# A change to a kernel

A Trainium2 kernel in raw Bass. Each change is traced through the code before it is run; then its result is given, and at the end why.

## The inputs

From the reference program:

~~~python
kernel_name = 'mk_flamingo_gated_d1_seqx_r4_f5b802'
~~~

The reference program's inputs, by name, type and shape:

~~~text
x: float32 [4, 512, 512]
ctx_512: float32 [4, 512, 128]
g_xattn: float32 [1]
g_ffn: float32 [1]
L0_xattn_Wq: float32 [128, 128]
L0_xattn_Wk: float32 [128, 128]
L0_xattn_gamma_raw: float32 []
L0_ffn_gate_w: float32 [8, 512]
L0_ffn_w1: float32 [8, 1024, 512]
L0_ffn_w2: float32 [8, 512, 1024]
L0_ffn_w3: float32 [8, 1024, 512]
~~~

## The kernel

This version passes the check below. Parts that the changes do not touch are left out, as marked.

~~~python
from contextlib import ExitStack
import concourse.bass as bass
from concourse import mybir
F32 = mybir.dt.float32
F32R = mybir.dt.float32r
BF16 = mybir.dt.bfloat16
F16 = mybir.dt.float16
I8 = mybir.dt.int8
I32 = mybir.dt.int32
U32 = mybir.dt.uint32
ALU = mybir.AluOpType
ACT = mybir.ActivationFunctionType
AX = mybir.AxisListType
P = 128
B, N, D = 4, 512, 512
TOKENS = B * N
TB = N // P
TILES = B * TB
HALF = TILES // 2
KTH = int(N * 0.3)
SIM_SCALE = 1.0 / (32.0 ** 0.5 * 4.0)
# ... lines 22 to 25 left out
COLS = 512
# ... lines 27 to 32 left out
META, TOKEN, SCALE, SHIFT = D, D + E, D + E + 1, D + E + 2
ROW = D + E + 3
GROUPS, OPS, OPW = 3, 4, 1024
SEARCH = 4
ON_VECTOR = 3
WINDOW = 8
AIM = KTH - (WINDOW + 1) / 2
NEWTON = 180.5
BIG = 3.0e38
# ... lines 42 to 47 stand in the diff
    found_x = found[P:P + TOKENS, 0:D].rearrange("(b i p) d -> b p i d", p=P, i=TB)
    found_meta = found[P:P + TOKENS, D:ROW].rearrange("(q i p) d -> q p i d", p=P, i=PAIR)
    x_tiles = x.rearrange("(b i p) d -> b p i d", p=P, i=TB)
    out_tiles = out[0:TOKENS, :].rearrange("(b i p) d -> b p i d", p=P, i=TB)
    w_groups = weights.rearrange("e p (q n) -> e q p n", q=GROUPS)
    stack = ExitStack()
    with stack:
        def sb(name, shape, dt=F32, on=stack):
            return on.enter_context(nc.sbuf_tensor(name, shape, dt))
        def sem(name):
            return stack.enter_context(nc.semaphore(name))
        raw = sb("raw", [P, GROUPS, OPS * OPW])
# ... lines 60 to 73 left out
        part1 = ExitStack()
        front = sb("front", [P, TILES * N + 4096 + WORK_END], F32, part1)
        S = front[:, 0:TILES * N].rearrange("p (t n) -> p t n", n=N)
        work = front[:, TILES * N:TILES * N + 4096 + WORK_END]
        xb = sb("xb", [P, B, TB, D], F32, part1)
        scratch = sb("scratch", [P, SCRATCH], F32, part1)
# ... lines 80 to 82 left out
        gate_c = sb("gate_c", [P, DC, E], F32, part1)
        row_sum = sb("row_sum", [P, TILES], F32, part1)
        minus_mean = sb("minus_mean", [P, B, TB], F32, part1)
        spread = sb("spread", [P, TILES], F32, part1)
        gap = sb("gap", [P, PAIR], F32, part1)
# ... lines 88 to 93 stand in the diff
        small = sb("small", [P, 16], F32, part1)
        sim_mv = sb("sim_mv", [P, TILES, 2], F32, part1)
        sim_sd = sb("sim_sd", [P, TILES], F32, part1)
        half_pow = sb("half_pow", [P, TILES], F32, part1)
        rsqrt_pow = sb("rsqrt_pow", [P, TB], F32, part1)
        low = sb("low", [P, TILES, 2], F32, part1)
        high = sb("high", [P, TILES, 2], F32, part1)
        probe = [sb(f"probe{k}", [P, TILES, 2], F32, part1) for k in range(2)]
        slope = sb("slope", [P, TILES], F32, part1)
        inv = sb("inv", [P, HALF], F32, part1)
        act_sum = sb("act_sum", [P, TILES], F32, part1)
        is_low = sb("is_low", [P, HALF, 2], I32, part1)
        is_high = sb("is_high", [P, HALF, 2], I32, part1)
        in_window = sb("in_window", [P, TILES], I32, part1)
        span = sb("span", [P, HALF, 2], F32, part1)
        frac = sb("frac", [P, HALF], F32, part1)
        count = sb("count", [P, TILES], F32, part1)
        top8 = sb("top8", [P, TILES, 8], F32, part1)
        rank8 = sb("rank8", [P, TILES, 8], F32, part1)
        pick = sb("pick", [P, TILES, 8], F32, part1)
        thr = sb("thr", [P, TILES], F32, part1)
# ... lines 115 to 118 left out
        ln_mv = sb("ln_mv", [P, B, TB, 2], F32, part1)
        ln_v = sb("ln_v", [P, 2, B, TB], F32, part1)
        ln_r = sb("ln_r", [P, 2, B, TB], F32, part1)
        ln_m = sb("ln_m", [P, 2, B, TB], F32, part1)
        ln_s = sb("ln_s", [P, B, TB], F32, part1)
        ln_o = sb("ln_o", [P, 2, B, TB], F32, part1)
        score, place = top8[:, 0:PAIR, :], top8[:, PAIR:2 * PAIR, :]
# ... lines 126 to 134 left out
        before = sb("before", [P, 3, E], BF16, part1)
# ... lines 136 to 144 left out
        meta = sb("meta", [P, B, TB, ROW - D], F32, part1)
        from_one = sb("from_one", [P, 2 * P], F16, part1)
        columns = sb("columns", [P, PLACES], F16, part1)
        number_h = sb("number_h", [P, TILES], F16, part1)
        number = sb("number", [P, TILES], F32, part1)
# ... lines 150 to 171 left out
        w_lo.append(w2_lo)
        ctx_sb = work[:, 0:2048].rearrange("p (b n) -> p b n", b=B)
        base_score = wk[:, :].rearrange("p (t e) -> p t e", e=E)
        wqk = scratch[:, 0:P]
        ones = scratch[:, P:2 * P]
# ... lines 177 to 197 stand in the diff
        even = [S[:, TB * k:TB * (k + 1), :] for k in (0, 1, 2, 1)]
        bank = [stack.enter_context(nc.psum_tensor(f"bank{k}", [P, COLS], F32)) for k in range(8)]
        GATE, UP, Y_BANK, X_BANK = (0, 2), (1, 3), 7, 6
        H_BANK = (4, 5)
        X_FIRST = 0
        base_ps = bank[7][:, 256:256 + TILES * E].rearrange("p (t e) -> p t e", e=E)
        gate_ps = bank[6][:, 64:64 + E]
        settled_ps = bank[6][0:1, 64:65]
        scores_ps = [bank[k][:, 128:128 + PAIR * E].rearrange("p (i e) -> p i e", e=E) for k in (7, 5)]
        rank_ps = [bank[k][:, 0:PAIR * E].rearrange("p (i e) -> p i e", e=E) for k in (7, 5)]
        early_ps = bank[7][:, PAIR * E:PAIR * E + 1]
        total_ps = bank[5][:, PAIR * E:PAIR * E + E]
        early_row_ps = bank[7][:, 96:98]
        turned_ps = [bank[k][0:E, :] for k in (4, 6, 4, 6)]
        rows_ps = bank[6][:, 0:PLACES]
        wqk_in, gate_in, gain_in_s = sem("wqk_in"), sem("gate_in"), sem("gain_in_s")
        ctx_in = [sem(f"ctx_in{b}") for b in range(B)]
        x_in = [sem(f"x_in{b}") for b in range(B)]
        xT_in = [sem(f"xT_in{b}") for b in range(B)]
        raw_in = [sem(f"raw_in{q}") for q in range(GROUPS)]
        raw_in_0 = [sem(f"raw_in_0_{q}") for q in range(GROUPS)]
        hi_in = [sem(f"hi_in{q}") for q in range(2)]
        consts = sem("consts")
        wqk_mm, wqk_set = sem("wqk_mm"), sem("wqk_set")
        qk_mm, qk_out, sim_mm, sim_out = sem("qk_mm"), sem("qk_out"), sem("sim_mm"), sem("sim_out")
        sim_moments, sd_set = sem("sim_moments"), sem("sd_set")
# ... lines 224 to 230 stand in the diff
        ln1_set, ln2_set, pads_in, blank_in = sem("ln1_set"), sem("ln2_set"), sem("pads_in"), sem("blank_in")
        sig_set, A_set, AA_mm, x1_set = sem("sig_set"), sem("A_set"), sem("AA_mm"), sem("x1_set")
        x1_stored = [sem(f"x1_stored{b}") for b in range(B)]
        x1_found, meta_found = [sem(f"x1_found{b}") for b in range(B)], [sem(f"meta_found{q}") for q in range(2)]
        scores_mm, meta_set = sem("scores_mm"), sem("meta_set")
        turned_mm, turned_out = sem("turned_mm"), sem("turned_out")
        gate_sums, gate_set, base_mm, base_out, even_out = sem("gate_sums"), sem("gate_set"), sem("base_mm"), sem("base_out"), sem("even_out")
        ones_set, mean_set, spread_set = sem("ones_set"), sem("mean_set"), sem("spread_set")
        lead_set, share_set, mask_set, rank_mm = sem("lead_set"), sem("share_set"), sem("mask_set"), sem("rank_mm")
        place_set, slot_set, column_set, rows_mm = sem("place_set"), sem("slot_set"), sem("column_set"), sem("rows_mm")
        early_hot_set, early_row_mm, early_row_set = sem("early_hot_set"), sem("early_row_mm"), sem("early_row_set")
        table_set, pool_step = sem("table_set"), sem("pool_step")
        hi_set = [sem(f"hi_set{q}") for q in range(GROUPS)]
        lo_set = [sem(f"lo_set{q}") for q in range(GROUPS)]
        xtile_free, y_out = sem("xtile_free"), sem("y_out")
        xtile_in, xn_set, xT_mm, xhi_set, xT_set = sem("xtile_in"), sem("xn_set"), sem("xT_mm"), sem("xhi_set"), sem("xT_set")
        gate_mm, piece_done = [sem("gate_mm0"), sem("gate_mm1")], [sem(f"piece_done{q}") for q in range(GROUPS)]
        silu_set, h_set = [sem("silu_set0"), sem("silu_set1")], [sem("h_set0"), sem("h_set1")]
        hT_mm, hhi_set = [sem("hT_mm0"), sem("hT_mm1")], [sem("hhi_set0"), sem("hhi_set1")]
        hT_set = [sem("hT_set0"), sem("hT_set1")]
        y_set, y_added = sem("y_set"), sem("y_added")
# ... lines 252 to 259 left out
        def _(sp):
            sp.dma_start(wq[:, :], wq_rows).then_inc(wqk_in, 16)
            sp.dma_start(wk[:, :], wk_rows).then_inc(wqk_in, 16)
            for b in range(B):
                sp.dma_start(ctx_sb[:, b, :], ctxT[:, b, :]).then_inc(ctx_in[b], 16)
            sp.dma_start(gate_w[:, :, :], gateT).then_inc(gate_in, 16)
            for b in range(B):
                sp.dma_start(xb[:, b, :, :], x_tiles[b]).then_inc(x_in[b], 16)
            def load_xT(b):
                sp.dma_start(xT_in_raw[b % 2], xT[b]).then_inc(xT_in[b], 16)
            load_xT(0)
            load_xT(1)
            sp.dma_start(raw[:, 0, :], w_groups[0, 0]).then_inc(raw_in_0[0], 16)
            sp.wait_ge(consts, 1)
            sp.dma_start(found[P + PAIR * P:P + TOKENS, :].rearrange("(i p) d -> p i d", p=P),
                         pad.unsqueeze(1).to_broadcast([P, PAIR, ROW])).then_inc(blank_in, 16)
            for b in range(2, B):
                sp.wait_ge(base_mm, b - 1)
# ... lines 278 to 284 stand in the diff
                if b >= 2:
                    sp.wait_ge(blank_in, 16)
                sp.dma_start(found_x[b], xb[:, b, :, :]).then_inc(x1_found[b], 16)
                sp.dma_start(out_tiles[b], xb[:, b, :, :]).then_inc(x1_stored[b], 16)
            def store_meta(q):
                sp.wait_ge(meta_set, q + 1)
                sp.dma_start(found_meta[q], meta[:, 2 * q:2 * q + 2, :, :].rearrange("p b i n -> p (b i) n")).then_inc(meta_found[q], 16)
# ... lines 292 to 297 left out
            def next_weights(e):
                for q in range(GROUPS):
                    sp.wait_ge(lo_set[q], OPS * e + OPS)
                    sp.dma_start(raw[:, q, :], w_groups[bass.ds(e + 1, 1), q, :, :].squeeze(0)).then_inc(raw_in[q], 16)
            next_weights(0)
            with sp.Fori(1, E - 1) as e:
                next_weights(e)
        @block.gpsimd
        def _(pool):
            nc.gpsimd.memset(half_pow[:, :], 0.5)
            nc.gpsimd.memset(rsqrt_pow[:, :], -0.5)
            nc.gpsimd.memset(ident[:, :], 0.0)
            nc.gpsimd.memset(no_shift[:, :], 0)
# ... lines 311 to 316 stand in the diff
            nc.gpsimd.iota(rank8[:, :, :], [[0, TILES], [1, 8]], 1, 0, allow_small_or_imprecise_dtypes=True)
            nc.gpsimd.iota(expert_no[:, :], [[1, E]], 0, 0, allow_small_or_imprecise_dtypes=True)
            nc.gpsimd.iota(region_row[:, :, :], [[0, PAIR], [REGION, E]], 0, 0, allow_small_or_imprecise_dtypes=True)
            nc.gpsimd.iota(token_i, [[P, TILES]], 0, 1)
            nc.gpsimd.iota(from_one[:, :], [[1, 2 * P]], 1, 0, allow_small_or_imprecise_dtypes=True)
            nc.gpsimd.iota(columns[:, :], [[1, PLACES]], 0, 0, allow_small_or_imprecise_dtypes=True)
            nc.gpsimd.iota(number_h[:, :], [[P, TILES]], 1, 1, allow_small_or_imprecise_dtypes=True)
            nc.gpsimd.iota(number[:, :], [[P, TILES]], 1, 1, allow_small_or_imprecise_dtypes=True)
            nc.gpsimd.iota(pad_row[:, :], [[0, 1]], 1 - P, 1, allow_small_or_imprecise_dtypes=True)
            nc.gpsimd.memset(least[:, :], 1.0)
            nc.gpsimd.memset(zero[:, :], 0.0)
# ... lines 328 to 333 stand in the diff
            nc.gpsimd.memset(least[:, 0:1], float(WRITTEN + 1))
            pool.drain()
            nc.gpsimd.memset(small[:, 0:1], 0.0).then_inc(consts, 1)
            pool.wait_ge(consts, 1)
            pool.dma_start(out[TOKENS:TOKENS + P, :], pad[:, 0:D]).then_inc(y_added, 16)
            pool.dma_start(found[0:P, :], pad).then_inc(pads_in, 16)
            for half in range(2):
                ts = slice(half * HALF, (half + 1) * HALF)
# ... lines 342 to 350 left out
            def base_scales(b):
                pool.wait_ge(ln1_stats, b + 1)
                then(nc.gpsimd.tensor_scalar(ln_v[:, 0, b, :], ln_mv[:, b, :, 1], EPS, 1.0, ALU.add, ALU.mult))
                then(nc.gpsimd.tensor_tensor(ln_r[:, 0, b, :], ln_v[:, 0, b, :], rsqrt_pow[:, :], ALU.pow))
                then(nc.gpsimd.tensor_tensor(ln_m[:, 0, b, :], ln_r[:, 0, b, :], ln_mv[:, b, :, 0], ALU.mult))
                nc.gpsimd.tensor_scalar(ln_s[:, b, :], ln_r[:, 0, b, :], c1, 1.0, ALU.mult, ALU.add)
                nc.gpsimd.tensor_scalar(ln_o[:, 0, b, :], ln_m[:, 0, b, :], neg_c1, 1.0, ALU.mult, ALU.mult).then_inc(ln1_set, 1)
            def row_scales(b):
                pool.wait_ge(spread_set, b + 1)
                then(nc.gpsimd.tensor_scalar(ln_v[:, 1, b, :], spread[:, TB * b:TB * (b + 1)], 1.0 / D, EPS, ALU.mult, ALU.add))
                then(nc.gpsimd.tensor_tensor(meta[:, b, :, SCALE - D], ln_v[:, 1, b, :], rsqrt_pow[:, :], ALU.pow))
                nc.gpsimd.tensor_tensor(meta[:, b, :, SHIFT - D], meta[:, b, :, SCALE - D], minus_mean[:, b, :], ALU.mult).then_inc(ln2_set, 1)
            def columns_of(q):
                pool.wait_ge(place_set, q + 1)
                for m in range(PICKS):
                    last = nc.gpsimd.tensor_scalar(in_column[q][:, m, :], columns[:, :], column[:, q, m // 2, m % 2:m % 2 + 1], 1.0,
                                                   ALU.is_equal, ALU.mult)
                last.then_inc(column_set, 1)
            def gather(at):
                nc.gpsimd.indirect_dma_start(
                    xtile[:, :], None, found, bass.IndirectOffsetOnAxis(ap=at, axis=0),
# ... lines 372 to 374 left out
            for b in range(B):
                base_scales(b)
                pool.drain()
                for i in range(TB):
                    nc.gpsimd.tensor_scalar(xb[:, b, i, :], xb[:, b, i, :], ln_s[:, b, i:i + 1],
                                            ln_o[:, 0, b, i:i + 1], ALU.mult, ALU.add).then_inc(base_set, 1)
            row_scales(0)
            row_scales(1)
            pool.wait_ge(pads_in, 16)
            pool.wait_ge(blank_in, 16)
# ... lines 385 to 392 left out
            pool.wait_ge(y_added, 16)
            for b in range(B):
                pool.wait_ge(x1_stored[b], 16)
            def add_y(g, and_next_x=True):
                pool.wait_ge(y_set, g + 1)
                nc.gpsimd.tensor_tensor(y_row[:, :], token_out[:, :], no_shift[:, :], ALU.add)
# ... lines 399 to 401 left out
                nc.gpsimd.indirect_dma_start(
                    out, bass.IndirectOffsetOnAxis(ap=y_row[:, 0:1], axis=0), y[:, :], None,
                    bounds_check=TOKENS + P - 1, oob_is_err=True, compute_op=ALU.add,
                ).then_inc(y_added, 16)
# ... lines 406 to 408 left out
            for b in range(2, B):
# ... lines 410 to 422 left out
            pool.wait_ge(y_added, end * 16 + 16)
            pool.wait_ge(xtile_in, end * 16 + 32)
        @block.tensor
        def _(pe):
            pe.wait_ge(wqk_in, 32)
            nc.tensor.matmul(bank[7][:, 0:P], wq[:, :], wk[:, :], start=True, stop=True).then_inc(wqk_mm, 1)
            def project(b):
                pe.wait_ge(ctx_in[b], 16)
                nc.tensor.matmul(bank[4 + b % 2][:, :], wqk[:, :], ctx_sb[:, b, :], start=True, stop=True).then_inc(qk_mm, 1)
            pe.wait_ge(wqk_set, 1)
            project(0)
            project(1)
            for b in range(B):
                pe.wait_ge(qk_out, b + 1)
# ... lines 437 to 443 stand in the diff
            pe.wait_ge(ones_set, 1)
            for c in range(DC):
                last = nc.tensor.matmul(gate_ps, ones, gate_w[:, c, :], start=(c == 0), stop=(c == DC - 1))
            last.then_inc(gate_sums, 1)
# ... lines 448 to 451 left out
                        last = nc.tensor.matmul(base_ps[:, TB * b + i, :], xT_in_raw[b % 2][:, c, i * P:(i + 1) * P], gate_c[:, c, :],
                                                start=(c == 0), stop=(c == DC - 1))
                last.then_inc(base_mm, 1)
            pe.wait_ge(consts, 1)
# ... lines 456 to 467 stand in the diff
                        pe.wait_ge(even_out, TB * (b - 1) + i + 1)
                    for j in range(TB):
                        nc.tensor.matmul(bank[i][:, j * P:(j + 1) * P], At[:, j, i * P:(i + 1) * P],
                                         ident[:, :], start=(j == 0), stop=False, is_transpose=True)
                    nc.tensor.matmul(bank[i][:, :], ident[:, :], At[:, i, :], start=False, stop=True).then_inc(AA_mm, 1)
# ... lines 473 to 485 left out
            def ranks(q):
                pe.wait_ge(mask_set, q + 1)
                nc.tensor.matmul(rank_ps[q], upper[:, :], mask[:, :, :], start=True, stop=False)
                for j in range(PAIR - 1):
                    nc.tensor.matmul(rank_ps[q][:, j + 1:, :], ones_b[:, :], mask[:, j:j + 1, :].to_broadcast([P, PAIR - 1 - j, E]),
                                     start=False, stop=False)
                nc.tensor.matmul(rank_ps[q], ones_b[:, :], before[:, q:q + 1, :].to_broadcast([P, PAIR, E]), start=False, stop=True)
                if q == 0:
                    last = nc.tensor.matmul(early_ps, ones_b[:, :], before[:, 1, 0:1], start=True, stop=True)
                else:
                    last = nc.tensor.matmul(total_ps, ones_b[:, :], before[:, 2, :], start=True, stop=True)
# ... lines 497 to 515 left out
            def transpose_x(n, into=X_BANK):
                pe.wait_ge(xn_set, n)
                for c in range(DC):
                    last = nc.tensor.transpose(bank[into][:, c * P:(c + 1) * P], xtile[:, c * P:(c + 1) * P], ident[:, :])
                last.then_inc(xT_mm, 1)
            def first_layer(s, which, c):
                into = (GATE if which == 0 else UP)[s]
                cols = slice(which * COLS, (which + 1) * COLS)
                last = three(bank[into][:, :], xT_hi[:, c, :], xT_lo[:, c, :], w_hi[s][:, c, cols], w_lo[s][:, c, cols],
# ... lines 525 to 528 left out
            def transpose_h(s):
                for c in range(DC):
                    last = nc.tensor.transpose(bank[H_BANK[s]][:, c * P:(c + 1) * P], h[:, s, c * P:(c + 1) * P], ident[:, :])
                last.then_inc(hT_mm[s], 1)
            def second_layer(chunks):
                for k in chunks:
                    s, cols = k // DC, slice(k % DC * P, (k % DC + 1) * P)
                    w_cols = slice(k % 2 * COLS, (k % 2 + 1) * COLS)
                    last = three(bank[Y_BANK][:, :], hT_hi[:, s, cols], hT_lo[:, s, cols], w_hi[2][:, k // 2, w_cols],
# ... lines 538 to 640 left out
        def _(act):
            act.dma_start(gain_in[:, :], gains.partition_broadcast(P)).then_inc(gain_in_s, 16)
            nc.scalar.preload_act_table(ACT.Sigmoid)
            act.wait_ge(gain_in_s, 16)
            nc.scalar.activation(tanh_x, gain_in[:, 0:1], ACT.Tanh)
            nc.scalar.activation(gamma, gain_in[:, 1:2], ACT.Sigmoid)
            nc.scalar.activation(tanh_f, gain_in[:, 2:3], ACT.Tanh).then_inc(gains_act, 1)
            act.wait_ge(wqk_mm, 1)
# ... lines 649 to 657 stand in the diff
                    nc.scalar.activation(S[:, b * TB + i, :], bank[i][:, :], ACT.Copy).then_inc(sim_out, 1)
            def count(half, k):
                act.wait_ge(probe_set[half], k + 1)
                for n in range(ON_VECTOR, HALF):
                    t = half * HALF + n
                    last = nc.scalar.activation(signs[half * (HALF - ON_VECTOR) + n - ON_VECTOR], S[:, t, :], ACT.Sign,
                                                bias=probe[k % 2][:, t, 0:1], scale=-1.0, accum_out=act_sum[:, t:t + 1])
# ... lines 665 to 670 left out
            projected(3)
            similar(2)
            similar(3)
            count(0, 0)
            for k in range(SEARCH):
# ... lines 676 to 692 stand in the diff
                    act.wait_ge(x1_set, 2 * TB)
                for i in tiles:
                    act.wait_ge(AA_mm, TB * b + i + 1)
                    nc.scalar.activation(even[b][:, i, :], bank[i][:, :], ACT.Copy, scale=c2).then_inc(even_out, 1)
            def spreads(b):
# ... lines 698 to 700 left out
                for i in range(TB):
                    t = TB * b + i
                    last = nc.scalar.activation(squares[b // 2][:, i, :], xb[:, b, i, :], ACT.Square, bias=minus_mean[:, b, i:i + 1],
                                                scale=1.0, accum_out=spread[:, t:t + 1])
                last.then_inc(spread_set, 1)
            def shares(q):
                act.wait_ge(lead_set, q + 1)
                nc.scalar.activation(share[:, :, :], lead[:, :, :], ACT.Sigmoid).then_inc(share_set, 1)
            def normal_x(n):
                act.wait_ge(xtile_in, n * 16)
                nc.scalar.activation(xtile[:, 0:D], xtile[:, 0:D], ACT.Identity, bias=xtile[:, SHIFT:SHIFT + 1],
                                     scale=xtile[:, SCALE:SCALE + 1]).then_inc(xn_set, 1)
            def x_high(n, of=X_BANK):
# ... lines 714 to 729 stand in the diff
            even_rows(0)
            sigmoids(2)
            even_rows(1)
            sigmoids(3)
            turned_scores(0)
# ... lines 735 to 748 left out
            act.wait_ge(spread_set, B)
            act.wait_ge(scores_mm, B)
# ... lines 751 to 754 left out
            def silu(s, nth):
                act.wait_ge(gate_mm[s], nth)
                nc.scalar.activation(act_g[:, s, :], bank[GATE[s]][:, :], ACT.Silu).then_inc(silu_set[s], 1)
            def h_high(s, nth):
                act.wait_ge(hT_mm[s], nth)
                nc.scalar.activation(hT_hi[:, s, :], bank[H_BANK[s]][:, :], ACT.Copy).then_inc(hhi_set[s], 1)
# ... lines 761 to 769 left out
            def fresh_high(q, j, done):
                act.wait_ge(piece_done[q], done[j])
                split_high(q, [j])
            with act.Fori(0, E) as e:
                change = entry(act, 2, e, 0, 1 << 20)
                arrived = act.snap(e * 16 + 16)
                with blocks(act, e) as g:
                    nth = act.snap(g + 1)
                    with act.If(g == change):
                        done = [act.snap(g * OPS + j + 1) for j in range(OPS)]
                        act.wait_ge(raw_in[0], arrived)
                        fresh_high(0, 0, done)
                        fresh_high(0, 1, done)
                        fresh_high(0, 2, done)
                        silu(0, nth)
                        normal_x(nth + 1)
                        fresh_high(0, 3, done)
                        act.wait_ge(raw_in[1], arrived)
                        fresh_high(1, 0, done)
                        fresh_high(1, 1, done)
                        silu(1, nth)
                        h_high(0, nth)
                        fresh_high(1, 2, done)
                        x_high(nth + 1)
                        h_high(1, nth)
                        fresh_high(1, 3, done)
                        act.wait_ge(raw_in[2], arrived)
                        for j in range(OPS):
                            fresh_high(2, j, done)
# ... lines 799 to 807 left out
        def _(dve):
            V = nc.vector
            def row_moments(b, tiles):
                for i in tiles:
# ... lines 812 to 822 left out
            def sim_rows(b):
                for i in range(TB):
                    dve.wait_ge(sim_out, TB * b + i + 1)
# ... lines 826 to 832 left out
            V.memset(high[:, :, 1], 58.9)
            def first_probes(half):
                ts = slice(half * HALF, (half + 1) * HALF)
                dve.wait_ge(sd_set, half + 1)
                V.scalar_tensor_tensor(probe[0][:, ts, 0], sim_sd[:, ts], 0.5, sim_mv[:, ts, 0], ALU.mult, ALU.add).then_inc(probe_set[half], 1)
                V.scalar_tensor_tensor(low[:, ts, 0], sim_sd[:, ts], -0.2, sim_mv[:, ts, 0], ALU.mult, ALU.add)
                V.scalar_tensor_tensor(high[:, ts, 0], sim_sd[:, ts], 1.2, sim_mv[:, ts, 0], ALU.mult, ALU.add)
                V.tensor_scalar(slope[:, ts], sim_sd[:, ts], 1.0 / NEWTON, None, ALU.mult)
                dve.drain()
            def flag(half, k):
                for n in range(ON_VECTOR):
                    t = half * HALF + n
                    V.tensor_scalar(flags[n], S[:, t, :], probe[k % 2][:, t, 0:1], None, ALU.is_ge, ALU.add,
                                    accum_out=probe[k % 2][:, t, 1:2])
            def all_counts(half, k):
                dve.wait_ge(act_counted[half], k + 1)
                at = slice(half * HALF + ON_VECTOR, (half + 1) * HALF)
                V.tensor_scalar(probe[k % 2][:, at, 1], act_sum[:, at], -0.5, N / 2.0, ALU.mult, ALU.add)
                dve.drain()
            def tighten(half, k):
                ts = slice(half * HALF, (half + 1) * HALF)
                now = probe[k % 2]
                counts = now[:, ts, 1:2].to_broadcast([P, HALF, 2])
                V.tensor_scalar(is_low[:, :, :], counts, float(KTH), None, ALU.is_ge)
                V.tensor_scalar(is_high[:, :, :], counts, float(KTH), None, ALU.is_lt)
                dve.drain()
                V.copy_predicated(low[:, ts, :], is_low[:, :, :], now[:, ts, :])
                V.copy_predicated(high[:, ts, :], is_high[:, :, :], now[:, ts, :])
                dve.drain()
            def second_probes(half):
                ts = slice(half * HALF, (half + 1) * HALF)
                all_counts(half, 0)
                V.scalar_tensor_tensor(frac[:, :], probe[0][:, ts, 1], -AIM, slope[:, ts], ALU.add, ALU.mult)
                dve.drain()
                V.tensor_tensor(probe[1][:, ts, 0], probe[0][:, ts, 0], frac[:, :], ALU.add).then_inc(probe_set[half], 1)
                tighten(half, 0)
            def next_probes(half, k):
                ts = slice(half * HALF, (half + 1) * HALF)
                all_counts(half, k)
                tighten(half, k)
                V.tensor_tensor(span[:, :, :], low[:, ts, :], high[:, ts, :], ALU.subtract)
# ... lines 874 to 876 left out
                V.scalar_tensor_tensor(frac[:, :], low[:, ts, 1], -AIM, inv[:, :], ALU.add, ALU.mult)
                dve.drain()
                V.scalar_tensor_tensor(frac[:, :], frac[:, :], 0.95, span[:, :, 0], ALU.min, ALU.mult)
                dve.drain()
                V.tensor_tensor(probe[(k + 1) % 2][:, ts, 0], low[:, ts, 0], frac[:, :], ALU.subtract).then_inc(probe_set[half], 1)
                dve.drain()
            dve.wait_ge(gains_act, 1)
            V.tensor_tensor(small[:, 1:2], tanh_x, gamma, ALU.mult)
            dve.drain()
            V.tensor_tensor(c1, tanh_x, small[:, 1:2], ALU.subtract)
            V.tensor_scalar(c2, small[:, 1:2], 0.5, None, ALU.mult)
            dve.drain()
            V.tensor_scalar(neg_c1, c1, -1.0, None, ALU.mult).then_inc(gains_set, 1)
# ... lines 890 to 907 left out
            V.scalar_tensor_tensor(gate_c[:, :, :], gate_ps.unsqueeze(1).to_broadcast([P, DC, E]), -1.0 / D,
                                   gate_w[:, :, :], ALU.mult, ALU.add).then_inc(gate_set, 1)
            for k in range(1, SEARCH):
                for half in range(2):
                    flag(half, k)
                    next_probes(half, k)
                    if k == 1:
                        x_stats(2 + half)
# ... lines 916 to 949 stand in the diff
            V.tensor_reduce(thr[:, :], pick[:, :, :], AX.X, ALU.add)
            dve.wait_ge(settled_mm, 1)
            V.tensor_copy(settled_i[0:1, :], settled_ps)
            dve.drain()
            rows_settled = dve.value_load(settled_i[0:1, 0:1], min_val=0, max_val=TOKENS)
            with dve.If(rows_settled < TOKENS):
                with dve.Fori(0, TILES) as t:
                    V.tensor_copy(left_over, S[:, bass.ds(t, 1), :].squeeze(1))
                    dve.drain()
                    with dve.Fori(0, (KTH - 1) // 8):
                        V.max(max8[:, :], left_over)
                        dve.drain()
                        V.match_replace(left_over, max8[:, :], left_over, -BIG)
                        dve.drain()
                    V.max(max8[:, :], left_over)
                    dve.drain()
                    r = (KTH - 1) % 8
                    V.tensor_copy(thr[:, bass.ds(t, 1)], max8[:, r:r + 1])
                    dve.drain()
            with dve.Else():
                dve.nop()
            V.memset(small[:, 3:4], 0.0).then_inc(thr_set, 1)
            dve.drain()
            def mask_A(b):
# ... lines 974 to 980 stand in the diff
                for i in range(TB):
                    t = TB * b + i
                    dve.wait_ge(even_out, t + 1)
                    V.scalar_tensor_tensor(xb[:, b, i, :], even[b][:, i, :], 1.0, xb[:, b, i, :],
                                           ALU.mult, ALU.add, accum_out=row_sum[:, t:t + 1]).then_inc(x1_set, 1)
                dve.drain()
                V.tensor_scalar(minus_mean[:, b, :], row_sum[:, TB * b:TB * (b + 1)], -1.0 / D, None, ALU.mult).then_inc(mean_set, 1)
            def split_low(q, done, steps):
                for j in steps:
                    dve.wait_ge(hi_set[q], done * OPS + j + 1)
                    V.tensor_tensor(w_lo[q][:, j, :], raw[:, q, j * OPW:(j + 1) * OPW], w_hi[q][:, j, :].bitcast(F32),
                                    ALU.subtract).then_inc(lo_set[q], 1)
            def first_low(q, steps):
# ... lines 994 to 999 left out
                for j in steps:
                    V.tensor_tensor(w_lo[q][:, j, :], raw[:, q, j * OPW:(j + 1) * OPW], w_hi[q][:, j, :].bitcast(F32),
                                    ALU.subtract).then_inc(lo_set[q], 1)
            def choose(q):
                dve.wait_ge(scores_mm, 2 * q + 2)
                V.tensor_tensor(score[:, :, :], scores_ps[q], base_score[:, PAIR * q:PAIR * (q + 1), :], ALU.add)
# ... lines 1006 to 1015 left out
                V.tensor_tensor(chosen[:, :, :, :], expert_no[:, :].unsqueeze(1).unsqueeze(1).to_broadcast([P, PAIR, 2, E]), best_f[:, :, :].unsqueeze(3).to_broadcast([P, PAIR, 2, E]), ALU.is_equal)
                dve.drain()
                V.tensor_tensor(mask[:, :, :], chosen[:, :, 0, :], chosen[:, :, 1, :], ALU.add)
                V.tensor_reduce(mask_sum[:, :], chosen[:, :, :, :].rearrange("p i k e -> p e (i k)"), AX.X, ALU.add)
                dve.drain()
                V.tensor_tensor(before[:, q + 1, :], before[:, q, :], mask_sum[:, :], ALU.add).then_inc(mask_set, 1)
            def leads(q):
                dve.wait_ge(ln2_set, 2 * q + 2)
                scale = meta[:, 2 * q:2 * q + 2, :, SCALE - D]
                gaps = gap[:, :].rearrange("p (b i) -> p b i", b=2)
                for k, sign in enumerate((1.0, -1.0)):
                    last = V.scalar_tensor_tensor(lead[:, :, k].rearrange("p (b i) -> p b i", b=2), gaps, sign, scale, ALU.mult, ALU.mult)
                last.then_inc(lead_set, 1)
            def places(q):
                dve.wait_ge(rank_mm, q + 1)
                V.tensor_tensor(place[:, :, :], rank_ps[q], region_row[:, :, :], ALU.add)
                if q == 1:
                    V.tensor_scalar(blk_f[:, :], total_ps, float(P - 1), None, ALU.add)
                dve.drain()
            def slots_and_columns(q):
                V.tensor_tensor(place_of[:, :, :, :], chosen[:, :, :, :], place[:, :, :].unsqueeze(2).to_broadcast([P, PAIR, 2, E]), ALU.mult)
                dve.drain()
                V.tensor_reduce(place_f[:, :, :], place_of[:, :, :, :], AX.X, ALU.add)
# ... lines 1039 to 1045 left out
                V.scalar_tensor_tensor(slot[:, q, :, :], column[:, q, :, :], -float(P), place_f[:, :, :], ALU.mult, ALU.add)
                dve.drain()
                V.tensor_scalar(slot[:, q, :, :], slot[:, q, :, :], 1.0, None, ALU.add)
            def slots(q):
                dve.wait_ge(early_row_mm, 2 + q)
                dve.drain()
                for m in range(PICKS):
                    t = PAIR * q + m // 2
                    last = V.tensor_scalar(in_slot[q][:, m, :], from_one[:, 0:P], slot[:, q, m // 2, m % 2:m % 2 + 1], number[:, t:t + 1],
                                           ALU.is_equal, ALU.mult)
                last.then_inc(slot_set, 1)
            def weights_of(q):
                dve.wait_ge(share_set, q + 1)
                V.tensor_scalar(share[:, :, :], share[:, :, :], tanh_f, None, ALU.mult)
                dve.drain()
                V.tensor_tensor(weighed[:, :, :, :], chosen[:, :, :, :], share[:, :, :].unsqueeze(3).to_broadcast([P, PAIR, 2, E]), ALU.mult)
                dve.drain()
                V.tensor_tensor(meta[:, 2 * q:2 * q + 2, :, 0:E].rearrange("p b i e -> p (b i) e"), weighed[:, :, 0, :], weighed[:, :, 1, :],
                                ALU.add).then_inc(meta_set, 1)
            def early_places():
                V.scalar_tensor_tensor(early_slot[:, :], place[:, :, 0], 1.0, mask[:, :, 0], ALU.add, ALU.mult)
                dve.drain()
            def early_slots(step):
                if step > 0:
                    dve.wait_ge(early_row_mm, step)
                if step == 2:
# ... lines 1072 to 1074 left out
                    dve.wait_ge(spread_set, B)
# ... lines 1076 to 1079 left out
            def early_rows(k):
# ... lines 1081 to 1083 left out
                V.scalar_tensor_tensor(rows_now[:, :], early_row_ps[:, k:k + 1], float(P - 1), early_row[:, :],
                                       ALU.add, ALU.add).then_inc((early_row_set, xtile_free)[k], 1)
# ... lines 1086 to 1122 left out
            def place_columns(experts):
                for e in experts:
                    at = 0 if e == 0 else entry(dve, 0, e, 1, MOST_BLOCKS - 1)
# ... lines 1126 to 1142 left out
            def product(s, nth, ups):
                dve.wait_ge(silu_set[s], nth)
                dve.wait_ge(piece_done[s], ups)
                V.tensor_tensor(h[:, s, :], bank[UP[s]][:, :], act_g[:, s, :], ALU.mult).then_inc(h_set[s], 1)
            def h_low(s, nth):
                dve.wait_ge(hhi_set[s], nth)
                V.tensor_tensor(hT_lo[:, s, :], bank[H_BANK[s]][:, :], hT_hi[:, s, :].bitcast(F32), ALU.subtract).then_inc(hT_set[s], 1)
            def scale_y(e, g, ups):
                dve.wait_ge(piece_done[2], ups)
                dve.wait_ge(y_added, g * 16 + 16)
                V.tensor_scalar(y[:, :], bank[Y_BANK][:, :], meta_now[:, bass.ds(e, 1)], None, ALU.mult).then_inc(y_out, 1)
# ... lines 1154 to 1177 left out
            V.memset(small[:, 5:6], 0.0).then_inc(y_out, 1)
# ... lines 1179 to 1269 left out
~~~

## The check

Each version is built for the chip and then run in the instruction-level simulator with its race detector on. The run must end, and the outputs must be finite and agree with the reference within bounds. A version can fail by a data race, a semaphore race, a deadlock, NaN or inf, wrong values, a read of memory that it has not written, or a refusal by the build. The simulator fills memory that was never written with NaN and refuses most reads of bytes that still belong to an earlier tile. The race detector takes semaphore waits and drains, with what follows from them, as order. Queue order serves between TensorE's matmuls and transposes, except in the row-tile case below; on another engine it does not order a compute instruction's write after an earlier compute instruction's read, whatever the distance. It also counts as data races, when nothing orders them, two engines on one PSUM bank and 32-partition quadrant, reads included; two matmuls from different row tiles of one tiling mode into one bank and quadrant; and two Pool instructions in which different Q7 cores both read or both write the same 16 partitions, the cores being counted from each operand's start partition. A wait on an engine's compute instruction covers its earlier compute instructions. Most reads of SBUF or PSUM bytes last written under another tensor's name are refused, padding included.

## Change 1, to the kernel above

~~~diff
--- before.py
+++ after.py
@@ -42,6 +42,11 @@
 WORK_END = 2064
 SCRATCH = TB * N + 2 * N
 WARM = 10
+SIGNED = [1, 3, 5, 7, 9, 11, 13, 15]
+FLAGGED = [t for t in range(TILES) if t not in SIGNED]
+RING = 6
+AHEAD = 5
+HUGE = float(2 ** 100)
 MOST_BLOCKS = 2 * TOKENS // P + E + WRITTEN
 def build(nc, x, xT, ctxT, wq_rows, wk_rows, gateT, weights, gains, out):
     found = nc.dram_tensor("found", (P + TOKENS, ROW), F32).ap()
@@ -88,6 +93,9 @@
         upper = sb("upper", [P, P], BF16, part1)
         ones_b = sb("ones_b", [P, P], BF16, part1)
         ones_f = sb("ones_f", [P, 1], F32, part1)
+        huge = sb("huge", [P, P], BF16, part1)
+        minus_huge = sb("minus_huge", [P, P], BF16, part1)
+        flag_sum = sb("flag_sum", [P, TILES], F32, part1)
         gain_in = sb("gain_in", [P, 3], F32, part1)
         gain = sb("gain", [P, 6], F32, part1)
         tanh_x, gamma, tanh_f, c1, c2, neg_c1 = (gain[:, k:k + 1] for k in range(6))
@@ -177,21 +185,20 @@
         sim_stats = scratch[:, 2 * P:2 * P + 6 * TILES].rearrange("p (b i s) -> p b i s", b=B, s=6)
         pad = scratch[:, 512:512 + ROW]
         xT_in_raw = [raw[:, 1, DC * N * k:DC * N * (k + 1)].rearrange("p (c n) -> p c n", c=DC) for k in range(2)]
-        QT = [work[:, 2048 + N * k:2048 + N * (k + 1)] for k in range(2)]
-        flags = [work[:, 3072 + 256 * k:3328 + 256 * k].bitcast(BF16) for k in range(ON_VECTOR)]
-        signs = [work[:, 3840 + 128 * k:3968 + 128 * k].bitcast(I8) for k in range(2 * (HALF - ON_VECTOR))]
-        IN_WORK = (4096 + WORK_END) // N
-        masked = [work[:, N * k:N * (k + 1)] for k in range(IN_WORK)]
-        masked += [scratch[:, N * k:N * (k + 1)] for k in range(TILES - IN_WORK)]
-        below = [raw[:, 2, 128 * k:128 * (k + 1)].bitcast(I8) for k in range(TILES)]
-        left_over = masked[TILES - 1]
-        A = [work[:, 2048 * k:2048 * (k + 1)].rearrange("p (i n) -> p i n", i=TB) for k in range(2)]
+        QT = [work[:, 2048 + N * k:2048 + N * (k + 1)] for k in range(B)]
+        flags = [work[:, 4096 + 256 * k:4352 + 256 * k].bitcast(BF16) for k in range(ON_VECTOR)]
+        signs = [work[:, 4864 + 128 * k:4992 + 128 * k].bitcast(I8) for k in range(2 * (HALF - ON_VECTOR))]
+        over = [work[:, 4096 + 256 * k:4352 + 256 * k].bitcast(BF16) for k in range(HALF)]
+        over += [raw[:, 2, 256 * k:256 * (k + 1)].bitcast(BF16) for k in range(HALF)]
+        left_over = work[:, 4096:4096 + N]
+        A_at = [scratch[:, 0:2048], work[:, 2048:4096], work[:, 0:2048], work[:, 2048:4096]]
+        A = [at.rearrange("p (i n) -> p i n", i=TB) for at in A_at]
         routing = [scratch, xb[:, 2:4, :, :].rearrange("p b i n -> p (b i n)")]
         SLOTS = PICKS * P // 2
         in_slot = [r[:, 0:SLOTS].bitcast(F16).rearrange("p (m s) -> p m s", s=P) for r in routing]
         in_column = [r[:, SLOTS:SLOTS + PICKS * PLACES // 2].bitcast(F16).rearrange("p (m c) -> p m c", m=PICKS) for r in routing]
         early_hot = [in_slot[k][:, 0:PAIR, :] for k in (0, 0, 1)]
-        squares = [scratch[:, 0:TB * N].rearrange("p (i n) -> p i n", n=N), A[0]]
+        squares = [scratch[:, 0:TB * N].rearrange("p (i n) -> p i n", n=N), A[2]]
         turned = [scratch[0:E, TB * N + N * k:TB * N + N * (k + 1)] for k in range(2)] + [S[0:E, 3 * TB + k, :] for k in range(2)]
         region_rows_at = scratch[:, 0:PLACES]
         token_i = meta[:, :, :, TOKEN - D].bitcast(I32)
@@ -224,7 +231,8 @@
         probe_set = [sem("probe_set0"), sem("probe_set1")]
         act_counted = [sem("act_counted0"), sem("act_counted1")]
         probe_final, masked_set = sem("probe_final"), sem("masked_set")
-        top8_set, half_counted, all_counted = sem("top8_set"), sem("half_counted"), sem("all_counted")
+        flag_set, sign_set = sem("flag_set"), sem("sign_set")
+        top8_set = sem("top8_set")
         settled_set, settled_mm, thr_set = sem("settled_set"), sem("settled_mm"), sem("thr_set")
         gains_act, gains_set = sem("gains_act"), sem("gains_set")
         ln1_stats, base_set = sem("ln1_stats"), sem("base_set")
@@ -278,7 +286,7 @@
                 load_xT(b)
             sp.wait_ge(base_mm, B)
             sp.dma_start(raw[:, 1, :], w_groups[0, 1]).then_inc(raw_in_0[1], 16)
-            sp.wait_ge(all_counted, 1)
+            sp.wait_ge(masked_set, TILES)
             sp.dma_start(raw[:, 2, :], w_groups[0, 2]).then_inc(raw_in_0[2], 16)
             def store_x1(b):
                 sp.wait_ge(x1_set, TB * (b + 1))
@@ -311,6 +319,8 @@
             nc.gpsimd.memset(upper[:, :], 1.0)
             nc.gpsimd.memset(ones_b[:, :], 1.0)
             nc.gpsimd.memset(ones_f[:, :], 1.0)
+            nc.gpsimd.memset(huge[:, :], 0.0)
+            nc.gpsimd.memset(minus_huge[:, :], 0.0)
             nc.gpsimd.memset(pad, 0.0)
             nc.gpsimd.memset(before[:, 0, :], 0.0)
             nc.gpsimd.memset(ones, 1.0).then_inc(ones_set, 1)
@@ -328,6 +338,9 @@
             pool.drain()
             nc.gpsimd.affine_select(out=ident[:, :], in_=ident[:, :], compare_op=ALU.not_equal, fill=1.0,
                                     base=0, pattern=[[-1, P]], channel_multiplier=1)
+            for diagonal, value in ((huge, HUGE), (minus_huge, -HUGE)):
+                nc.gpsimd.affine_select(out=diagonal[:, :], in_=diagonal[:, :], compare_op=ALU.not_equal, fill=value,
+                                        base=0, pattern=[[-1, P]], channel_multiplier=1)
             nc.gpsimd.affine_select(out=upper[:, :], in_=upper[:, :], compare_op=ALU.is_gt, fill=0.0,
                                     base=0, pattern=[[1, P]], channel_multiplier=-1)
             nc.gpsimd.iota(pad[:, TOKEN:TOKEN + 1].bitcast(I32), [[0, 1]], TOKENS, 1)
@@ -437,7 +450,7 @@
                 for i in range(TB):
                     if b > 0:
                         pe.wait_ge(sim_out, TB * (b - 1) + i + 1)
-                    nc.tensor.matmul(bank[i][:, :], QT[b % 2][:, i * P:(i + 1) * P], ctx_sb[:, b, :], start=True, stop=True).then_inc(sim_mm, 1)
+                    nc.tensor.matmul(bank[i][:, :], QT[b][:, i * P:(i + 1) * P], ctx_sb[:, b, :], start=True, stop=True).then_inc(sim_mm, 1)
                 if b + 2 < B:
                     project(b + 2)
             pe.wait_ge(gate_in, 16)
@@ -456,12 +469,38 @@
             pe.wait_ge(gate_set, 1)
             for b in range(B):
                 base_scores(b)
+            def product_of(t, start, stop):
+                b, i = t // TB, t % TB
+                return nc.tensor.matmul(bank[t % RING][:, :], QT[b][:, i * P:(i + 1) * P], ctx_sb[:, b, :], start=start, stop=stop)
+            def open_tile(t):
+                if t >= RING:
+                    pe.wait_ge(top8_set, t - RING + 1)
+                if t in FLAGGED:
+                    product_of(t, True, False)
+            def close_tile(t):
+                if t in FLAGGED:
+                    pe.wait_ge(flag_set, FLAGGED.index(t) + 1)
+                    last = nc.tensor.matmul(bank[t % RING][:, :], minus_huge[:, :], over[t], start=False, stop=True)
+                else:
+                    pe.wait_ge(sign_set, SIGNED.index(t) + 1)
+                    nc.tensor.matmul(bank[t % RING][:, :], huge[:, :], over[t], start=True, stop=False)
+                    nc.tensor.matmul(bank[t % RING][:, :].rearrange("p (j n) -> p j n", j=TB), minus_huge[:, :],
+                                     ones_b[:, :].unsqueeze(1).to_broadcast([P, TB, P]), start=False, stop=False)
+                    last = product_of(t, False, True)
+                last.then_inc(masked_set, 1)
+            pe.wait_ge(sim_out, TILES)
+            for t in range(AHEAD):
+                open_tile(t)
+            for t in range(TILES):
+                close_tile(t)
+                if t + AHEAD < TILES:
+                    open_tile(t + AHEAD)
             pe.wait_ge(settled_set, 1)
             nc.tensor.matmul(settled_ps, ones_f[:, :], settled[:, :], start=True, stop=True).then_inc(settled_mm, 1)
             for _ in range(WARM):
                 nc.tensor.matmul(bank[5][:, 0:P], ident[:, :], ident[:, :], start=True, stop=True)
             def add_transposed(b, tiles):
-                At = A[b % 2]
+                At = A[b]
                 pe.wait_ge(A_set, b + 1)
                 for i in tiles:
                     if b > 0:
@@ -649,9 +688,7 @@
             nc.scalar.activation(wqk[:, :], bank[7][:, 0:P], ACT.Copy).then_inc(wqk_set, 1)
             def projected(b):
                 act.wait_ge(qk_mm, b + 1)
-                if b >= 2:
-                    act.wait_ge(sim_mm, TB * (b - 1))
-                nc.scalar.activation(QT[b % 2], bank[4 + b % 2][:, :], ACT.Copy).then_inc(qk_out, 1)
+                nc.scalar.activation(QT[b], bank[4 + b % 2][:, :], ACT.Copy).then_inc(qk_out, 1)
             def similar(b):
                 for i in range(TB):
                     act.wait_ge(sim_mm, b * TB + i + 1)
@@ -676,17 +713,22 @@
                 count(1, k)
                 if k + 1 < SEARCH:
                     count(0, k + 1)
-            def count_masked(t):
-                return nc.scalar.activation(below[t], masked[t], ACT.Sign, bias=small[:, 6:7], scale=1.0,
-                                            accum_out=act_sum[:, t:t + 1])
+            def sign_of(t):
+                nc.scalar.activation(over[t], S[:, t, :], ACT.Sign, bias=probe[SEARCH % 2][:, t, 0:1], scale=-1.0,
+                                     accum_out=act_sum[:, t:t + 1]).then_inc(sign_set, 1)
             def split_high(q, steps):
                 for j in steps:
                     nc.scalar.activation(w_hi[q][:, j, :], raw[:, q, j * OPW:(j + 1) * OPW], ACT.Copy).then_inc(hi_set[q], 1)
             def sigmoids(b):
-                if b >= 2:
-                    act.wait_ge(AA_mm, TB * (b - 1))
-                act.wait_ge(top8_set, TILES // 2)
-                nc.scalar.activation(A[b % 2], S[:, b * TB:(b + 1) * TB, :], ACT.Sigmoid, scale=SIM_SCALE).then_inc(sig_set, 1)
+                if b == 0:
+                    act.wait_ge(y_added, 16)
+                    act.wait_ge(pads_in, 16)
+                    act.wait_ge(blank_in, 16)
+                else:
+                    act.wait_ge(masked_set, TILES)
+                if b == 3:
+                    act.wait_ge(AA_mm, TB * 2)
+                nc.scalar.activation(A[b], S[:, b * TB:(b + 1) * TB, :], ACT.Sigmoid, scale=SIM_SCALE).then_inc(sig_set, 1)
             def even_rows(b, tiles=range(TB)):
                 if b == 3:
                     act.wait_ge(turned_mm, 2)
@@ -714,16 +756,10 @@
                 act.wait_ge(xT_mm, n)
                 nc.scalar.activation(xT_hi[:, :, :], bank[of][:, :].rearrange("p (c n) -> p c n", c=DC), ACT.Copy).then_inc(xhi_set, 1)
             act.wait_ge(probe_final, 1)
-            for t in range(TILES):
-                if t == 3 * TB:
-                    act.wait_ge(half_counted, 1)
-                    sigmoids(0)
-                    sigmoids(1)
-                act.wait_ge(masked_set, t + 1)
-                last = count_masked(t)
-                if t == TILES // 2 - 1:
-                    last.then_inc(half_counted, 1)
-            last.then_inc(all_counted, 1)
+            for t in SIGNED:
+                sign_of(t)
+            sigmoids(0)
+            sigmoids(1)
             def turned_scores(b):
                 act.wait_ge(turned_mm, b + 1)
                 nc.scalar.activation(turned[b], turned_ps[b], ACT.Copy).then_inc(turned_out, 1)
@@ -916,34 +952,38 @@
             V.tensor_scalar(in_window[:, :], high[:, :, 1], float(KTH - WINDOW), None, ALU.is_ge)
             dve.drain()
             last_probe = probe[SEARCH % 2]
-            V.copy_predicated(last_probe[:, :, 0], in_window[:, :], high[:, :, 0])
+            V.copy_predicated(last_probe[:, :, 0], in_window[:, :], high[:, :, 0]).then_inc(probe_final, 1)
             dve.drain()
-            V.memset(small[:, 6:7], BIG / 4).then_inc(probe_final, 1)
-            dve.drain()
-            for pair in range(TILES // 4):
-                tiles = range(pair * 4, pair * 4 + 4)
-                if pair == IN_WORK // 4:
-                    dve.wait_ge(y_added, 16)
-                    dve.wait_ge(pads_in, 16)
-                    dve.wait_ge(blank_in, 16)
-                for t in tiles:
-                    V.tensor_scalar(masked[t], S[:, t, :], last_probe[:, t, 0:1], -BIG, ALU.is_ge, ALU.mult)
-                dve.drain()
-                for t in tiles:
-                    V.tensor_tensor(masked[t], masked[t], S[:, t, :], ALU.add).then_inc(masked_set, 1)
-                dve.drain()
-                for t in tiles:
-                    V.max(top8[:, t, :], masked[t]).then_inc(top8_set, 1)
+            def take_out(t):
+                V.tensor_scalar(over[t], S[:, t, :], last_probe[:, t, 0:1], None, ALU.is_ge, ALU.add,
+                                accum_out=flag_sum[:, t:t + 1]).then_inc(flag_set, 1)
+            def next_eight(t):
+                dve.wait_ge(masked_set, t + 1)
+                V.max(top8[:, t, :], bank[t % RING][:, :]).then_inc(top8_set, 1)
+            for t in FLAGGED[0:3]:
+                take_out(t)
+            done = 3
+            for t in range(TILES - 2):
+                next_eight(t)
+                if done < len(FLAGGED) and FLAGGED[done] <= t + AHEAD:
+                    take_out(FLAGGED[done])
+                    done += 1
             dve.wait_ge(base_mm, B)
             dve.wait_ge(ln1_set, B)
             V.tensor_tensor(base_score[:, :, :], base_ps, ln_s[:, :, :].rearrange("p b i -> p (b i)").unsqueeze(2).to_broadcast([P, TILES, E]),
                             ALU.mult).then_inc(base_out, 1)
-            dve.wait_ge(all_counted, 1)
-            V.tensor_scalar(count[:, :], act_sum[:, :], 0.5, float(KTH) - N / 2.0, ALU.mult, ALU.add)
+            dve.wait_ge(sign_set, len(SIGNED))
+            dve.drain()
+            V.tensor_scalar(count[:, :], flag_sum[:, :], -1.0, float(KTH), ALU.mult, ALU.add)
+            dve.drain()
+            for t in SIGNED:
+                V.tensor_scalar(count[:, t:t + 1], act_sum[:, t:t + 1], 0.5, float(KTH) - N / 2.0, ALU.mult, ALU.add)
             dve.drain()
             V.tensor_tensor(pick[:, :, :], rank8[:, :, :], count[:, :].unsqueeze(2).to_broadcast([P, TILES, 8]), ALU.is_equal)
             dve.drain()
             V.tensor_reduce(settled[:, :], pick[:, :, :], AX.XY, ALU.add).then_inc(settled_set, 1)
+            for t in range(TILES - 2, TILES):
+                next_eight(t)
             dve.drain()
             V.tensor_tensor(pick[:, :, :], pick[:, :, :], top8[:, :, :], ALU.mult)
             dve.drain()
@@ -974,7 +1014,7 @@
                 dve.wait_ge(sig_set, b + 1)
                 for i in range(TB):
                     t = b * TB + i
-                    last = V.scalar_tensor_tensor(A[b % 2][:, i, :], S[:, t, :], thr[:, t:t + 1], A[b % 2][:, i, :],
+                    last = V.scalar_tensor_tensor(A[b][:, i, :], S[:, t, :], thr[:, t:t + 1], A[b][:, i, :],
                                                   ALU.is_ge, ALU.mult)
                 last.then_inc(A_set, 1)
             def x1(b):
~~~

### Trace

1. Hunks in order.
 - Constants: SIGNED is the odd tiles, FLAGGED the even ones (TILES = 16), RING = 6, AHEAD = 5, HUGE = 2^100.
 - New SBUF: `huge`, `minus_huge` (bf16 [P,P]) and `flag_sum` ([P,16] F32).
 - Views: `QT` has four slots; `flags` and `signs` move up; `over`, `left_over`, `A_at` and `squares[1]` are re-laid on `work`, `scratch` and `raw[:, 2]`.
 - Semaphores: `flag_set` and `sign_set` are added; `half_counted` and `all_counted` go.
 - SP: the `raw[:, 2]` load waits `masked_set` 16.
 - Pool: memsets and `affine_select` of the two diagonals.
 - PE: `QT[b]`; open/close of 16 tiles in banks 0 to 5; `A[b]`.
 - ACT: `projected` loses a wait; `sign_of` is new; `sigmoids` gets new waits.
 - DVE: `take_out`, `next_eight`, and a new `count` calculation; `mask_A` uses `A[b]`.

2. Extents. `QT[3]` ends at 2048+2048 = 4096. `flags` ends at 4864; `signs` has 10 slots and ends at 6144. `over[0..7]` ends at 4096+2048 = 6144, and `work` is 6160 long. `over[8..15]` takes columns 0 to 2047 of `raw[:, 2]`, whose row is 4096. The SBUF growth is 256+256+64 bytes per partition; the total cannot be formed from the printed lines.

3. Are the diagonals ready? They are memset, then a `pool.drain()` stands before the selects, and another drain precedes `memset(small[:, 0:1], 0.0).then_inc(consts, 1)`. PE runs `pe.wait_ge(consts, 1)` before `base_scores`, hence before the tiles. `ones_b` is covered too.

4. Is dropping the `sim_mm` wait in `projected` safe? Each `b` has its own `QT` slot, so nothing is overwritten. Banks 4 and 5 are still ordered by `qk_out`.

5. Do the tiles deadlock? DVE takes out 0, 2, 4. PE opens 0 to 4 (product for 0, 2, 4), closes 0 on `flag_set` 1 and opens 5; it then closes 1 on `sign_set` 1, and `open_tile(6)` waits `top8_set` 1. DVE runs `next_eight(0)`; FLAGGED[3] = 6 exceeds 5, so nothing is taken. After `next_eight(1)`, 6 <= 6, so tile 6 is taken and `flag_set` becomes 4, which `close_tile(6)` wants. In the middle, tile 10 is taken after `next_eight(5)`. Tile 14 is taken after `next_eight(9)`, giving `flag_set` 8. `open_tile(15)` waits `top8_set` 10, reached by `next_eight(9)`. ACT supplies `sign_set` to 8 without waiting on PE. Every wait is met.

6. Do PE and DVE meet on a bank? `open_tile(t+5)` uses the bank of tile t-1 and waits `top8_set` t, the completion of that tile's `V.max`. Signed tiles first write in `close_tile`, later than that wait. The first use of banks 0 to 3 follows `pe.wait_ge(sim_out, TILES)`; banks 4 and 5 follow the `qk_out` waits. `settled_ps` is in bank 6 and `base_ps` in bank 7, outside the ring. The WARM matmuls in bank 5 follow `settled_set`, after DVE has read tile 11, the last in that bank. Banks 2 and 3 hold tiles 14 and 15; the transposes there wait `A_set`, which follows those reads in DVE's chain.

7. Are the values right? For a flagged tile, the product is followed by -2^100 on elements at or above the probe, and zero elsewhere. For a signed tile, `over` is +1 below the probe and -1 above: 2^100 - 2^100 = 0, then the product is added, so elements below keep S; those above hold about -2^101. `start=True` on the first matmul resets the bank as the Trainium skill's PSUM page requires for a group, and each bank holds one open group. VectorE may read fp32 PSUM.

8. Does writing `over` race with old `flags` and `signs`? ACT waits `probe_final`, now on the last `copy_predicated`, which covers DVE's earlier flag writes and its reads of `act_sum`. DVE has waited for ACT's counts through `act_counted` in `all_counts`, so `signs` is finished when `take_out(4)` writes 5120 to 5375. DVE drains before `take_out`, so the probe is settled for it as well.

9. `A[0]` in `scratch`. It covers `wqk`, `ones`, `sim_stats` and `pad`. The `pad` DMAs are closed by the waits on `y_added` 16, `pads_in` and `blank_in`. PE's reads of `wqk` are closed by ACT's `projected(3)` wait. `ones` is read before `gate_sums`; DVE's `gate_c` calculation reads `gate_ps` before the search, though its exact wait is left out. `A[1]` overlays `QT` and waits `masked_set` 16, as does `A[2]` over `ctx_sb`. `A[3]` shares bytes with `A[1]` and waits `AA_mm` 8. `squares[0]` equals `A[0]`; the lines opening `spreads` are left out, so its wait is not visible.

10. SP loads `raw[:, 2]` after `masked_set` 16, whose increments sit on PE's last matmul per tile, so `over[8..15]` has been consumed.

11. The counts. Who writes `flag_sum`? The only writer is `accum_out=flag_sum[:, t:t + 1]` in `take_out(t)`, called for `FLAGGED[0:3]` and `FLAGGED[done]`: columns 0, 2, 4, 6, 8, 10, 12, 14. The reader is `V.tensor_scalar(count[:, :], flag_sum[:, :], -1.0, float(KTH), ALU.mult, ALU.add)`: all 16 columns. Does anything fill columns 1, 3, ..., 15? The Pool hunk memsets only `huge` and `minus_huge`; the name is new with this change, so unchanged left-out lines cannot write it; ACT's `sign_of` accumulates in `act_sum`.

12. Does the later overwrite rescue it? `for t in SIGNED: V.tensor_scalar(count[:, t:t + 1], act_sum[:, t:t + 1], ...)` replaces the odd columns of `count` after a drain, so the garbage would not reach `pick`. The result would thus be right arithmetically. The read itself still takes eight columns of bytes that no instruction wrote under `flag_sum`; the check fails a read of unwritten memory, and the simulator holds NaN there. Nothing conditional stands in front of the line, so it happens on every schedule.

13. After it: `sign_set` 8 orders `act_sum`, and `rank8` is 1 to 8, so `pick` is consistent. `left_over` on `over[0..1]` follows all `masked_set` reads. `small[:, 6:7]` loses its memset, and its printed reader is gone as well.

14. Weighing. The ring, the bank order and the buffer reuse hold on the printed lines. The one certain fault is the full-width read of `flag_sum` with its odd columns never written. The forecast is a refusal at that VectorE instruction as an uninitialised read; a report as NaN on the way is the nearest alternative, and a pass is possible only if the discarded columns go unnoticed.

Verdict before the run: it reads memory that it has not written, or goes out of bounds (chance of passing: 6 in 100).

### Result

The version read memory that it had not written, or went out of bounds.

~~~text
RuntimeError: Attempt to read data for sbuf tensor flag_sum (id: 38) accessed memory that's partially uninitialized
~~~

## Trying a fix

Steps 11 and 12 found it: the message's `flag_sum` is the full-width operand of the `count` line, partially uninitialized because only the `FLAGGED` columns are written. The repair reads exactly those columns; the `SIGNED` loop already reads only its own.

~~~diff
--- before.py
+++ after.py
@@ -975,5 +975,6 @@
             dve.wait_ge(sign_set, len(SIGNED))
             dve.drain()
-            V.tensor_scalar(count[:, :], flag_sum[:, :], -1.0, float(KTH), ALU.mult, ALU.add)
+            for t in FLAGGED:
+                V.tensor_scalar(count[:, t:t + 1], flag_sum[:, t:t + 1], -1.0, float(KTH), ALU.mult, ALU.add)
             dve.drain()
             for t in SIGNED:
~~~

Eight one-column reads replace the wide one, each of a column that `take_out` wrote before the preceding drain. `FLAGGED` and `SIGNED` together fill all 16 columns of `count` before `pick` reads them. No space, semaphore or cross-engine order is added. The remaining risk is a second fault behind the refusal, in the reuse of `scratch` or `work` by lines left out; the printed ring and waits hold, so a pass is likely. Chance of passing: 83 in 100.

The patched version passed the check.

The run confirms the cause and the layout in the simulator; the patched version was not run on a chip. The patch cures the fault: no unwritten column of `flag_sum` is read any more, while `count` ends with the same values. It gives up one wide instruction for eight narrow ones, and no overlap between engines. No other place needs the same mending: the `SIGNED` loop reads only columns of `act_sum` that `sign_of` wrote.

## Why change 1 failed

The deciding rule is the check's own: a VectorE instruction may not read memory that was never written, even where the result is replaced later.

Before the change the same full-width form was safe. `count` was then computed from `act_sum`, and `count_masked(t)` ran for every `t in range(TILES)`, so each column had a writer. Splitting the tiles between two accumulators removed that cover.

By the code a chip would discard the garbage in the failing version, so only the checker objects; this was not run on a chip.

The trace in hindsight. The forecast was right. Step 11 decided it by listing the writers of `flag_sum` against its full-width read, and step 12 rightly saw that the odd columns of `count` are replaced afterwards. Steps 2 and 9 rested on left-out lines: the SBUF total, the exact wait before the `gate_c` calculation and the opening of `spreads`. Step 9 also names `sim_stats` under `A[0]` without closing its readers. The patched version keeps that layout, so its run answers those doubts for the simulator only.

To carry over. When a change splits tiles between two engines' accumulators, compare the columns each accumulator receives with the columns its later reader takes, even where the surplus results are overwritten.
